# A change to a kernel

A Trainium2 kernel in raw Bass. Each change is traced through the code before it is run; then its result is given, and at the end why.

## The kernel

This version passes the check below. Parts that the changes do not touch are left out, as marked.

~~~python
from contextlib import ExitStack
import concourse.bass as bass
from concourse import mybir
F32 = mybir.dt.float32
F16 = mybir.dt.float16
BF16 = mybir.dt.bfloat16
ALU = mybir.AluOpType
ACT = mybir.ActivationFunctionType
AX_X = mybir.AxisListType.X
P = 128
D = 128
KC = 77
NH = 16
HD = D // NH
VSCALE = 1 / 8
FD = 2 * HD
# ... lines 17 to 19 left out
QC = 8
QG = P // QC
KT = KC + P - QC
# ... lines 23 to 25 left out
NE = 8
GB = 4
GT = GB * P
AH = 50
MAX_K = 6
# ... lines 31 to 33 left out
FULL = NE * (I0 // P)
HALF = P // 2
REST = I0 % P - HALF
# ... lines 37 to 42 stand in the diff
        return
    eng.wait_ge(sem, value)
def inside(n, lo, hi):
    return lo <= n < hi if isinstance(n, int) else True
def slots(eng, first, lo, hi, last, body):
    for n in range(first, lo):
# ... lines 49 to 57 left out
def layernorm_constants(nc, name, stats, mean, rstd, B, shift=None):
    with ExitStack() as ctx:
        def sb(n, w):
            return ctx.enter_context(nc.sbuf_tensor(f"{name}_{n}", [P, w], F32))
# ... lines 62 to 66 left out
            def _(act):
                act.wait_ge(step, 6)
                nc.scalar.activation(sd[:, :], var[:, :], ACT.Sqrt).then_inc(root, 1)
# ... lines 70 to 96 left out
def load_x(nc, B, x, x_all, stats):
    G = 4
    with ExitStack() as ctx:
        loaded = [ctx.enter_context(nc.semaphore(f"x_loaded{g}")) for g in range(G)]
        with nc.Block(name="load") as block:
            @block.sync
            def _(sp):
                for g in range(G):
                    own = slice(g * B // G, (g + 1) * B // G)
                    sp.dma_start(x_all[:, own, :], x[:, own, :]).then_inc(loaded[g], 16)
            @block.vector
            def _(dve):
                for g in range(G):
# ... lines 110 to 116 stand in the diff
            return ctx.enter_context(nc.sbuf_tensor("a0_" + n, s, d))
        def parts(n, s):
            return [sb(f"{n}_{k}", s, F16) for k in ("high", "low")]
        def ps(n):
            return ctx.enter_context(nc.psum_tensor("a0_" + n, [P, 512], F32))
        def sem(n):
            own_semaphores.append(nc.alloc_semaphore("a0_" + n))
            return own_semaphores[-1]
# ... lines 125 to 129 left out
        xn = [sb(f"xn{p}", [P, D]) for p in range(2)]
# ... lines 131 to 135 left out
        mixed_t = [sb(f"mixed_t{p}", [P, 2, P]) for p in range(2)]
        top = [sb(f"top{k}", [P, HQ]) for k in range(4)]
        prob = [sb(f"prob{k}", [P, HQ, KC]) for k in range(4)]
# ... lines 139 to 144 stand in the diff
        prep_ps, fin_ps = ps("prep"), ps("fin")
        weights_in, ctx_in = sem("weights_in"), [sem(f"ctx_in{p}") for p in range(2)]
        weights_ready = sem("weights_ready")
        xn_ready, xn_t, xn_copied = sem("xn_ready"), sem("xn_t"), sem("xn_copied")
# ... lines 149 to 157 left out
        LO, HI, LAST = 4, B - 4, B + 3
        WEIGHTS = [(w_rep, io["fm_w"]), (w_sign, io["fm_sign"]), (b_rep, io["fm_b"]), (b_sign, io["row_sign"]),
                   (head_mask, io["head_mask"]), (fc_b, io["fc_b"])]
        with nc.Block(name="a0") as block:
            @block.sync
            def _(sp):
# ... lines 164 to 166 left out
                def slot(n, p):
                    if inside(n, 0, B):
                        wait(sp, z_ready, n - 1)
                        sp.dma_start(xc[p][:, P:P + KC], io["ctx"][:, n, :]).then_inc(ctx_in[p], 16)
                slots(sp, 0, LO, HI, B, slot)
            @block.tensor
            def _(pe):
                def prep_turn(n, p):
                    if inside(n, 0, B):
                        pe.wait_ge(xn_ready, n + 1)
                        wait(pe, value_low, n - 1)
                        wait(pe, feat_ready, n)
                        nc.tensor.transpose(prep_ps[:, 0:P], xn[p][:, :], ident[:, :]).then_inc(xn_t, 1)
                def prep_z(n, p):
                    if inside(n, 0, B):
# ... lines 182 to 188 stand in the diff
                        mm.then_inc(z_ready, 1)
                def prep_value(n, p):
                    if inside(n, 0, B):
                        pe.wait_ge(feat_ready, min(n + 2, B) if isinstance(n, int) else n + 2)
                        for c in range(2):
                            mm = nc.tensor.transpose(prep_ps[0:KC, P * c:P * (c + 1)], feat[p][:, c, P:P + KC],
                                                     ident[:, :])
                        mm.then_inc(value_t, 1)
                def scores(n, p, c):
                    if inside(n, 0, B):
                        pe.wait_ge(kfeat_ready, 2 * n + c + 1)
                        wait(pe, shifted, 4 * n + 2 * c)
                        for r in range(2):
                            own = slice(HALF * r, HALF * (r + 1))
# ... lines 203 to 267 left out
            def _(act):
                def copy_xn(n, p):
                    if inside(n, 0, B):
                        act.wait_ge(xn_t, n + 1)
                        wait(act, z_ready, n - 1)
                        nc.scalar.activation(xc[p][:, 0:P], prep_ps[:, 0:P], ACT.Copy).then_inc(xn_copied, 1)
# ... lines 274 to 308 left out
                def normalize(n, p):
                    if inside(n, 0, B):
                        wait(act, xn_t, n - 1)
                        nc.scalar.activation(xn[p][:, :], x_all[:, n, :], ACT.Identity, bias=xn_shift[:, n, :],
                                             scale=rstd[:, n, :]).then_inc(xn_ready, 1)
                def slot(n, p):
                    o = 1 - p
                    exp(n - 1, 3)
                    copy_xn(n + 1, o)
                    normalize(n + 3, o)
# ... lines 319 to 323 left out
                    features(n + 1, o)
                    exp(n, 1)
                    high_value(n, p)
# ... lines 327 to 333 stand in the diff
                for p in range(2):
                    for k in range(2):
                        nc.gpsimd.memset(vfeat[p][k][:, :, FD:FD + 1], VSCALE * (1 - k))
                def low_prob(n):
                    if inside(n, 0, B):
                        pool.wait_ge(prob_3_whole, n + 1)
                        pool.wait_ge(prob_high, 4 * n + 4)
                        nc.gpsimd.tensor_tensor(prob_t[3][1][:, :, :], prob_3[:, :, :], prob_t[3][0][:, :, :],
                                                ALU.subtract).then_inc(prob_3_low, 1)
                def mask_keys(n, p):
                    if inside(n, 0, B):
                        pool.wait_ge(feat_ready, n + 1)
                        wait(pool, score_ready, 4 * n - 4)
                        for c in range(2):
                            nc.gpsimd.tensor_tensor(
                                kfeat[p][:, c, :, :], feat[p][:, c, P:P + KC].unsqueeze(1).broadcast_to([P, HQ, KC]),
                                own_mask[:, :].unsqueeze(2).broadcast_to([P, HQ, KC]), ALU.mult).then_inc(kfeat_ready, 1)
                def add_bias(n):
                    if inside(n, 0, B):
                        nc.gpsimd.tensor_tensor(x_all[:, n, :], x_all[:, n, :], fc_b[:, :],
                                                ALU.add).then_inc(x_biased, 1)
# ... lines 355 to 362 stand in the diff
                dve.wait_ge(weights_in, 16 * (len(WEIGHTS) + 1))
                nc.vector.tensor_tensor(
                    fm_w[:, :, :].rearrange("r c (g e) -> r (c g) e", e=HD),
                    w_rep[:, :].unsqueeze(1).broadcast_to([P, 2 * 8 * 2, HD]),
                    w_sign[:, :].unsqueeze(2).broadcast_to([P, 2 * 8 * 2, HD]), ALU.mult).then_inc(weights_ready, 1)
                nc.vector.tensor_tensor(own_mask[:, :], head_mask[:, 0:HQ], head_mask[:, HQ:2 * HQ],
                                        ALU.add).then_inc(weights_ready, 1)
                nc.vector.tensor_tensor(fm_b[:, :], b_rep[:, :], b_sign[:, :], ALU.mult).then_inc(weights_ready, 1)
                nc.vector.tensor_scalar(fc_w[:, :, :], fc_w[:, :, :], gates[:, 0:1], None,
                                        ALU.mult).then_inc(weights_ready, 1)
# ... lines 373 to 445 left out
        loaded = [ctx.enter_context(nc.semaphore(f"{name}_loaded{k}")) for k in range(len(parts))]
        high_ready = ctx.enter_context(nc.semaphore(f"{name}_high_ready"))
        stage = [ctx.enter_context(nc.sbuf_tensor(f"{name}_stage{k}", list(high.shape), F32))
                 for k, (_, high, _, _) in enumerate(parts)]
        with nc.Block(name=name) as block:
            @block.sync
            def _(sp):
                for k, (t, (src, _, _, _)) in enumerate(zip(stage, parts)):
                    sp.dma_start(t[:, :, :], src).then_inc(loaded[k], 16)
            @block.scalar
            def _(act):
                for k, (t, (_, high, _, scale)) in enumerate(zip(stage, parts)):
                    act.wait_ge(loaded[k], 16)
                    nc.scalar.activation(high, t[:, :, :], ACT.Copy, scale=scale).then_inc(high_ready, 1)
            @block.vector
            def _(dve):
                for k, (t, (_, high, low, scale)) in enumerate(zip(stage, parts)):
                    dve.wait_ge(high_ready, k + 1)
                    flat = [v.rearrange("p a b -> p (a b)") for v in (t[:, :, :], high, low)]
                    nc.vector.scalar_tensor_tensor(out=flat[2], in0=flat[0], scalar=scale, in1=flat[1],
                                                   op0=ALU.mult, op1=ALU.subtract)
def whole(t, src):
    return [(t[:, :, :], src)]
def inner_columns(t, src):
    by_expert = src[:, 0, :].rearrange("p (e i) -> p e i", e=NE)
    cuts, to = [], 0
# ... lines 472 to 475 left out
    return cuts
def inner_rows(t, src):
    s = src.rearrange("r (e c) d -> r e c d", c=C0)
    full = t[:, 0:FULL, :].rearrange("r (e k) d -> r e k d", k=2)
    half = t[:, FULL:FULL + NE // 2, :]
    cuts = [(full[0:R0, :, 0, :], s[:, :, 0, :]), (full[R0:P, :, 0, :], s[0:P - R0, :, 1, :]),
            (full[0:2 * R0 - P, :, 1, :], s[P - R0:R0, :, 1, :]), (full[2 * R0 - P:P, :, 1, :], s[0:2 * P - 2 * R0, :, 2, :])]
    for h in range(2):
        own = s[2 * P - 2 * R0:2 * P - 2 * R0 + HALF, :, 2, :].rearrange("r (e h) d -> r e h d", h=2)[:, :, h, :]
        cuts.append((half[HALF * h:HALF * (h + 1), :, :], own))
# ... lines 486 to 689 stand in the diff
            return ctx.enter_context(nc.sbuf_tensor(f"{name}_{n}", s, F32))
        probs, rank, cmp_ = sb("probs", [P, B, NE]), sb("rank", [P, B, NE]), sb("cmp", [P, B, NE])
        one, total = sb("one", [P, B]), sb("total", [P, B])
        after = sb("after", [P, NE])
        first, allowed, best = sb("first", [P, MAX_K]), sb("allowed", [P, B]), sb("best", [P, B])
        if s_dram is not None:
            by_expert, turned = sb("by_expert", [P, NE, B]), sb("turned", [P, NE * B])
            turn_ps = ctx.enter_context(nc.psum_tensor(f"{name}_turn_ps", [P, NE * B], F32))
            scores_ready, turn_ready, turn_copied, stored = (ctx.enter_context(nc.semaphore(f"{name}_{n}"))
                                                             for n in ("scores_ready", "turn", "copied", "stored"))
# ... lines 700 to 716 left out
            def _(act):
                act.wait_ge(step, 2)
                nc.scalar.activation(probs[:, :, :], probs[:, :, :], ACT.Exp).then_inc(exped, 1)
                if s_dram is not None:
                    act.wait_ge(turn_ready, 1)
                    nc.scalar.activation(turned[:, :], turn_ps[:, :], ACT.Copy).then_inc(turn_copied, 1)
            if s_dram is not None:
                @block.tensor
                def _(pe):
                    pe.wait_ge(scores_ready, 1)
                    flat = by_expert[:, :, :].rearrange("q e n -> q (e n)")
                    for c in range(NE * B // P):
                        mm = nc.tensor.transpose(turn_ps[:, P * c:P * (c + 1)], flat[:, P * c:P * (c + 1)], ident[:, :])
                    mm.then_inc(turn_ready, 1)
# ... lines 731 to 775 left out
def scored_experts(nc, name, B, x_high, x_low, x_all, s_dram, w_in, w_down, stats):
    G, M, RING, LAG, BANKS = B // GB, M0, 7, 4, 3
    with ExitStack() as ctx:
        def sb(n, s, d=F32, k=RING):
            return [ctx.enter_context(nc.sbuf_tensor(f"{name}_{n}{j}", s, d)) for j in range(k)]
        def ps(n, k):
            return [ctx.enter_context(nc.psum_tensor(f"{name}_{n}{p}", [P, GT], F32)) for p in range(k)]
        def sem(n):
            return ctx.enter_context(nc.semaphore(f"{name}_{n}"))
        act_out, hidden = sb("act_out", [P, GT]), sb("hidden", [P, GT])
        high, low = sb("high", [P, GT], F16), sb("low", [P, GT], F16)
# ... lines 787 to 789 left out
        gate_ready, up_ready, act_ready, hidden_ready = sem("gate"), sem("up"), sem("act"), sem("hidden")
        scaled, high_ready, low_ready, down_done = sem("scaled"), sem("high"), sem("low"), sem("down")
# ... lines 792 to 917 left out
def experts(nc, name, B, x_high, x_low, x_all, scores, w_in, w_down, rows, per, lag, banks, out=None, stats=None):
    G, M = B // GB, NE * per
    with ExitStack() as ctx:
        def sb(n, s, d=F32):
            return [ctx.enter_context(nc.sbuf_tensor(f"{name}_{n}{k}", s, d)) for k in range(RING)]
        def ps(n, k):
            return [ctx.enter_context(nc.psum_tensor(f"{name}_{n}{p}", [P, GT], F32)) for p in range(k)]
        def sem(n):
            return ctx.enter_context(nc.semaphore(f"{name}_{n}"))
        act_out, hidden = sb("act_out", [rows, GT]), sb("hidden", [rows, GT])
        high, low = sb("high", [rows, GT], F16), sb("low", [rows, GT], F16)
        in_ps = [ps(f"in{k}_", banks) for k in range(len(w_in))]
        y_ps = ps("y", 2)
        in_ready, act_ready, hidden_ready = sem("in_ready"), sem("act_ready"), sem("hidden_ready")
        high_ready, low_ready, down_done = sem("high_ready"), sem("low_ready"), sem("down_done")
# ... lines 933 to 1037 left out
                def _(sp):
                    def group(g):
                        sp.wait_ge(x_ready, NE * (g + 1))
                        sp.dma_start(by_group[0][:, g, :], by_group[1][:, g, :]).then_inc(x_stored, 16)
                    by_group = [t.rearrange("q (g t) d -> q g (t d)", t=GB) for t in (out, x_all[:, :, :])]
                    groups(sp, group)
                    sp.wait_ge(x_stored, 16 * G)
def relative_attention(nc, B, io, x_all, stats, mean, rstd, xn_shift, ident, gates, q_dram, r_dram):
    with ExitStack() as ctx:
        def sb(n, s, d=F32):
            return ctx.enter_context(nc.sbuf_tensor("a1_" + n, s, d))
        def parts(n, s):
            return [sb(f"{n}_{k}", s, F16) for k in ("high", "low")]
        def ps(n):
            return ctx.enter_context(nc.psum_tensor("a1_" + n, [P, 512], F32))
        def sem(n):
            return ctx.enter_context(nc.semaphore("a1_" + n))
        w_q, w_rows, w_k, w_v = (parts(n, [P, 1, D]) for n in ("w_q", "w_rows", "w_k", "w_v"))
# ... lines 1056 to 1064 left out
        w_o, w_out = sb("w_o", [P, D]), parts("w_out", [P, D])
        b_q, b_k, b_v, b_o = sb("b_q", [P, 1]), sb("b_k", [P, 1]), sb("b_v", [P, P]), sb("b_o", [P, D])
        b_rows, head_mask, high_rows = sb("b_rows", [P, D]), sb("head_mask", [P, NH]), sb("high_rows", [P, 1])
        xn = [sb(f"xn{p}", [P, D]) for p in range(2)]
        xt = [parts(f"xt{p}", [P, P]) for p in range(2)]
# ... lines 1070 to 1093 left out
        weights_in, weights_ready, bias_ready = sem("weights_in"), sem("weights_ready"), sem("bias_ready")
        w_out_high, w_out_low, table_ready = sem("w_out_high"), sem("w_out_low"), sem("table_ready")
        cleared, q_zeroed = sem("cleared"), sem("q_zeroed")
        q_out, q_in, r_out, r_in = ([sem(f"{n}{p}") for p in range(2)] for n in ("q_out", "q_in", "r_out", "r_in"))
        xn_ready, xn_t = sem("xn_ready"), sem("xn_t")
# ... lines 1099 to 1109 left out
        FIRST, LO, HI, LAST = -4, 4, B - 4, B + 4
# ... lines 1111 to 1138 left out
                def slot(n, p):
                    read_relative(n - 2, p)
                    write_queries(n + 2, p)
                    write_relative(n - 1, 1 - p)
# ... lines 1143 to 1269 left out
                def copy_xn(n, p):
                    if inside(n, 0, B):
                        act.wait_ge(xn_t, n + 1)
                        wait(act, proj_ready, n - 1)
                        nc.scalar.activation(xt[p][0][:, :], prep_ps[:, 0:P], ACT.Copy).then_inc(xt_high, 1)
# ... lines 1275 to 1294 left out
                def normalize(n, p):
                    if inside(n, 0, B):
                        wait(act, xn_t, n - 1)
                        nc.scalar.activation(xn[p][:, :], x_all[:, n, :], ACT.Identity, bias=xn_shift[:, n, :],
                                             scale=rstd[:, n, :]).then_inc(xn_ready, 1)
# ... lines 1300 to 1381 left out
                def slot(n, p):
                    o = 1 - p
                    mask_queries(n + 1, o)
                    add_relative(n - 3, o)
                    add_bias(n)
                    divide(n - 3, o)
# ... lines 1388 to 1502 left out
def flamingo_kernel(nc, io, out):
    B = io["x"].shape[1]
    with ExitStack() as ctx:
        def sb(n, s):
            return ctx.enter_context(nc.sbuf_tensor(n, s, F32))
        x_all = sb("x_all", [P, B, D])
        stats, mean, rstd = sb("stats", [P, B, 6]), sb("mean", [P, B, 1]), sb("rstd", [P, B, 1])
        xn_shift = sb("xn_shift", [P, B, 1])
        ident, gates = sb("ident", [P, P]), sb("gates", [P, 4])
        consts_in = ctx.enter_context(nc.semaphore("consts_in"))
        gates_ready = ctx.enter_context(nc.semaphore("gates_ready"))
        with nc.Block(name="consts") as block:
            @block.scalar
            def _(act):
                act.dma_start(ident[:, :], io["ident"]).then_inc(consts_in, 16)
# ... lines 1518 to 1527 stand in the diff
        with ExitStack() as layer:
            def parts(n, s):
                return [layer.enter_context(nc.sbuf_tensor(f"{n}_{k}", s, F16)) for k in ("high", "low")]
            actor = layer.enter_context(nc.sbuf_tensor("actor", [P, B // GB, GB * MAX_K], F32))
# ... lines 1532 to 1540 stand in the diff
        q_dram = [nc.dram_tensor(f"queries{p}", [QG * Q_PITCH], F16).ap() for p in range(2)]
        r_dram = [nc.dram_tensor(f"relative_values{p}", [P, D], F32).ap() for p in range(2)]
        relative_attention(nc, B, io, x_all, stats, mean, rstd, xn_shift, ident, gates, q_dram, r_dram)
        layernorm_constants(nc, "ln3", stats, mean[:, :, 0], rstd[:, :, 0], B)
        with ExitStack() as layer:
# ... lines 1546 to 1553 stand in the diff
    B = a["x"].shape[0]
    row = np.arange(P)
    tile = np.tile
    d = {}
    d["x"] = a["x"].transpose(1, 0, 2)
    d["ident"] = np.eye(P, dtype=np.float32)
    d["gates"] = tile(np.stack([a["g_xattn"][0], a["g_ffn"][0], a["g_xattn"][1], a["g_ffn"][1]])[None, :], (P, 1))
# ... lines 1561 to 1573 left out
    d["actor_b2"] = tile(a["L0_ffn_actor_b2"][None, :], (P, 1))
# ... lines 1575 to 1604 left out
    io = {k: nc.dram_tensor(f"in_{k}", v.shape, mybir.dt.from_np(v.dtype), kind="ExternalInput").ap()
          for k, v in arrays.items()}
# ... lines 1607 to 1610 left out
~~~

## The check

Each version is built for the chip and then run in the instruction-level simulator with its race detector on. The run must end, and the outputs must be finite and agree with the reference within bounds. A version can fail by a data race, a semaphore race, a deadlock, NaN or inf, wrong values, a read of memory that it has not written, or a refusal by the build. The simulator fills memory that was never written with NaN and refuses most reads of bytes that still belong to an earlier tile.

## Change 1, to the kernel above

~~~diff
--- before.py
+++ after.py
@@ -37,6 +37,8 @@
 TILES = NE + NE // 2 + 1
 I1, R1, C1 = 256, 128, 2
 WSCALE = 256.0
+ROUTER_ROW = 32
+GELU_CUBE = 0.044715
 RING = 8
 def wait(eng, sem, value):
     if isinstance(value, int) and value <= 0:
@@ -110,7 +112,7 @@
                     dve.wait_ge(loaded[g], 16)
                     for n in range(g * B // G, (g + 1) * B // G):
                         nc.vector.bn_stats(stats[:, n, :], x_all[:, n, :])
-def feature_attention(nc, B, io, x_all, stats, mean, rstd, xn_shift, ident, gates):
+def feature_attention(nc, B, io, x_all, stats, mean, rstd, xn_shift, ident, gates, weights):
     with ExitStack() as ctx:
         own_semaphores = []
         def sb(n, s, d=F32):
@@ -139,6 +141,13 @@
         prob_t = [parts(f"prob_t{k}", [KC, HQ, P]) for k in range(4)]
         prob_3 = sb("prob_3", [KC, HQ, P])
         rden = [sb(f"rden{p}", [P, NH]) for p in range(2)]
+        stage = [sb(f"stage{k}", list(high.shape)) for k, (_, high, _, _) in enumerate(weights)]
+        stage_cuts = [cut(t, src) for t, (src, _, _, cut) in zip(stage, weights)]
+        stage_in = [sem(f"stage{k}_in") for k in range(len(weights))]
+        split = [[t[:, :, :].rearrange("p a b -> p (a b)").rearrange("p (g w) -> p g w", g=B - 8) for t in (t32, high, low)]
+                 for t32, (_, high, low, _) in zip(stage, weights)]
+        piece_scaled, piece_high = sem("piece_scaled"), sem("piece_high")
+        wscale = sb("wscale", [P, 1])
         score_ps = [ps(f"score{k}") for k in range(2)]
         trans_ps = [ps(f"trans{k}") for k in range(2)]
         mix_ps = [ps(f"mix{p}") for p in range(2)]
@@ -182,7 +191,7 @@
                         pe.wait_ge(xn_copied, n + 1)
                         pe.wait_ge(ctx_in[p], (n - p) * 8 + 16)
                         if isinstance(n, int) and n == 0:
-                            pe.wait_ge(weights_ready, 5)
+                            pe.wait_ge(weights_ready, 6)
                         for c in range(2):
                             mm = nc.tensor.matmul(prep_ps[:, 256 * c:256 * c + P + KC], fm_w[:, c, :], xc[p][:, :],
                                                   start=True, stop=True)
@@ -327,7 +336,10 @@
                     high_prob(n, 0)
                     high_prob(n, 1)
                     exp(n, 2)
-                act.wait_ge(weights_ready, 5)
+                for arrived, cuts in zip(stage_in, stage_cuts):
+                    for dst, src in cuts:
+                        act.dma_start(dst, src).then_inc(arrived, 16)
+                act.wait_ge(weights_ready, 6)
                 slots(act, -3, LO, HI, LAST, slot)
             @block.gpsimd
             def _(pool):
@@ -355,8 +367,23 @@
                 def slot(n, p):
                     low_prob(n - 1)
                     mask_keys(n + 1, 1 - p)
+                    if not isinstance(n, int):
+                        split_weights(n - LO)
                     add_bias(n)
-                pool.wait_ge(weights_ready, 5)
+                def split_weights(g):
+                    for k, (t32, high, low) in enumerate(split):
+                        pool.wait_ge(stage_in[k], 16 * len(stage_cuts[k]))
+                        nc.gpsimd.tensor_tensor(t32[:, g, :], t32[:, g, :],
+                                                wscale[:, :].broadcast_to(list(t32[:, 0, :].shape)),
+                                                ALU.mult).then_inc(piece_scaled, 1)
+                    pool.wait_ge(piece_scaled, 3 * g + 3)
+                    for t32, high, low in split:
+                        nc.gpsimd.tensor_copy(high[:, g, :], t32[:, g, :]).then_inc(piece_high, 1)
+                    pool.wait_ge(piece_high, 3 * g + 3)
+                    for t32, high, low in split:
+                        nc.gpsimd.tensor_tensor(low[:, g, :], t32[:, g, :], high[:, g, :], ALU.subtract)
+                nc.gpsimd.memset(wscale[:, :], WSCALE).then_inc(weights_ready, 1)
+                pool.wait_ge(weights_ready, 6)
                 slots(pool, -1, LO, HI, LAST, slot)
             @block.vector
             def _(dve):
@@ -486,204 +513,238 @@
     for e in range(NE):
         cuts.append((t[REST * e:REST * (e + 1), M0 - 1, :], s[R0 - REST:R0, e, 2, :]))
     return cuts
-def router(nc, name, B, io, x_all, mean, rstd, ident, x_high, x_low, logits, weights, actor=None):
-    G = B // GB
+def stacked_router(nc, name, B, io, x_all, mean, rstd, ident, x_high, x_low, logits, stack, weights, actor=None):
+    G, ROWS = B // GB, P // stack
+    S, TURN, XT = G // stack, 4, 2 * stack
+    OUT = MAX_K + NE if actor else P
     with ExitStack() as ctx:
         def sb(n, s):
             return ctx.enter_context(nc.sbuf_tensor(f"{name}_{n}", s, F32))
-        def ps(n):
-            return [ctx.enter_context(nc.psum_tensor(f"{name}_{n}{p}", [P, GT], F32)) for p in range(2)]
+        def ps(n, k):
+            return [ctx.enter_context(nc.psum_tensor(f"{name}_{n}{p}", [P, GT], F32)) for p in range(k)]
         def sem(n):
             return ctx.enter_context(nc.semaphore(f"{name}_{n}"))
-        w_router = sb("w_router", [P, NE])
+        w_rows = sb("w_rows", [P, ROWS])
         xn = [sb(f"xn{p}", [P, GB, D]) for p in range(2)]
-        xt = [sb(f"xt{p}", [P, GT]) for p in range(2)]
-        turn_ps, logit_ps = ps("turn_ps"), ps("logit_ps")
-        weights_in = sem("weights_in")
-        xn_ready, turned, xt_ready = sem("xn_ready"), sem("turned"), sem("xt_ready")
+        xt = [sb(f"xt{p}", [P, GT]) for p in range(XT)]
+        rows = [sb(f"rows{p}", [P, GT]) for p in range(2)]
+        turn_ps, rows_ps, out_ps = ps("turn_ps", TURN), ps("rows_ps", 2), ps("out_ps", 2)
+        cleared, loaded = sem("cleared"), sem("loaded")
+        xn_by_dve, xn_by_pool, turned, xt_ready = sem("xn_by_dve"), sem("xn_by_pool"), sem("turned"), sem("xt_ready")
         high_ready, low_ready = sem("high_ready"), sem("low_ready")
-        logits_ready, logits_copied = sem("logits_ready"), sem("logits_copied")
-        loads = [(w_router, io[name + "_router"])]
+        rows_ps_ready, rows_ready = sem("rows_ps_ready"), sem("rows_ready")
+        out_ready, out_copied = sem("out_ready"), sem("out_copied")
+        if actor:
+            bias, tanh_scale, half = sb("bias", [P, 1]), sb("tanh_scale", [P, 1]), sb("half", [P, 1])
+            w_out, b_out = sb("w_out", [P, stack * OUT]), sb("b_out", [P, MAX_K])
+            pre = [sb(f"pre{p}", [P, GT]) for p in range(2)]
+            cube = [sb(f"cube{p}", [P, GT]) for p in range(2)]
+            pre_ready, cube_ready, tanh_ready = sem("pre_ready"), sem("cube_ready"), sem("tanh_ready")
+            filled, halved = sem("filled"), sem("halved")
+            first = ROUTER_ROW
+            pieces = [(slice(0, first), slice(0, first)), (slice(first, AH), slice(first + NE, AH + NE))]
+            loads = [(w_rows[:, first:first + NE], io[name + "_router"]), (b_out[:, :], io["actor_b2"])]
+            for own, to in pieces:
+                loads.append((w_rows[:, to], io["actor_w1"][:, own]))
+            for j in range(stack):
+                for own, to in pieces:
+                    to = slice(ROWS * j + to.start, ROWS * j + to.stop)
+                    loads.append((bias[to, :], io["actor_b1"][own, :]))
+                    loads.append((w_out[to, OUT * j:OUT * j + MAX_K], io["actor_w2"][own, :]))
+                own = slice(ROWS * j + first, ROWS * j + first + NE)
+                loads.append((w_out[own, OUT * j + MAX_K:OUT * (j + 1)], io["ident"][0:NE, 0:NE]))
+        else:
+            loads = [(w_rows[:, 0:NE], io[name + "_router"])]
         stage = [sb(f"stage{k}", list(high.shape)) for k, (_, high, _, _) in enumerate(weights)]
-        pieces = [[t[:, :, :].rearrange("p a b -> p (a b)").rearrange("p (g w) -> p g w", g=G) for t in (t32, high, low)]
-                  for t32, (_, high, low, _) in zip(stage, weights)]
+        split = [[t[:, :, :].rearrange("p a b -> p (a b)").rearrange("p (g w) -> p g w", g=G) for t in (t32, high, low)]
+                 for t32, (_, high, low, _) in zip(stage, weights)]
         stage_cuts = [cut(t, src) for t, (src, _, _, cut) in zip(stage, weights)]
         stage_in = [sem(f"stage{k}_in") for k in range(len(weights))]
         weights_high = sem("weights_high")
-        if actor:
-            w1, b1 = sb("w1", [P, AH]), sb("b1", [AH, 1])
-            w2, b2 = sb("w2", [AH, MAX_K]), sb("b2", [P, MAX_K])
-            pre = [sb(f"pre{p}", [AH, GT]) for p in range(2)]
-            cube = [sb(f"cube{p}", [AH, GT]) for p in range(2)]
-            hidden = [sb(f"hidden{p}", [AH, GT]) for p in range(2)]
-            hidden_ps, actor_ps = ps("hidden_ps"), ps("actor_ps")
-            loads += [(w1, io["actor_w1"]), (b1, io["actor_b1"]), (w2, io["actor_w2"]), (b2, io["actor_b2"])]
-            w2_halved, pre_ps_ready, pre_ready = sem("w2_halved"), sem("pre_ps_ready"), sem("pre_ready")
-            square_ready, factor_ready, cube_ready = sem("square_ready"), sem("factor_ready"), sem("cube_ready")
-            tanh_ready, hidden_ready = sem("tanh_ready"), sem("hidden_ready")
-            actor_ready, actor_copied = sem("actor_ready"), sem("actor_copied")
+        def by_pool(g):
+            return (0, 1) if g % 2 == 0 else (0, 1, 2)
         with nc.Block(name=name) as block:
             @block.sync
             def _(sp):
+                sp.wait_ge(cleared, 4 if actor else 1)
                 for t, src in loads:
-                    sp.dma_start(t[:, :], src).then_inc(weights_in, 16)
+                    sp.dma_start(t, src).then_inc(loaded, 16)
                 for arrived, cuts in zip(stage_in, stage_cuts):
                     for dst, src in cuts:
                         sp.dma_start(dst, src).then_inc(arrived, 16)
-            LO, HI, LAST = 4, G - 2, G + 3
+            @block.gpsimd
+            def _(pool):
+                nc.gpsimd.memset(w_rows[:, :], 0.0).then_inc(cleared, 1)
+                if actor:
+                    nc.gpsimd.memset(w_out[:, :], 0.0).then_inc(cleared, 1)
+                    nc.gpsimd.memset(bias[:, :], 0.0).then_inc(cleared, 1)
+                def normalize(g):
+                    if inside(g, 0, G):
+                        wait(pool, turned, g - 1)
+                        for t in by_pool(g):
+                            n = GB * g + t
+                            last = nc.gpsimd.tensor_scalar(xn[g % 2][:, t, :], x_all[:, n, :], mean[:, n, :],
+                                                           rstd[:, n, :], ALU.subtract, ALU.mult)
+                        last.then_inc(xn_by_pool, 1)
+                for g in range(G):
+                    normalize(g)
             @block.vector
             def _(dve):
-                dve.wait_ge(weights_in, 16 * len(loads))
-                if actor:
-                    nc.vector.tensor_scalar(w2[:, :], w2[:, :], 0.5, None, ALU.mult).then_inc(w2_halved, 1)
-                def normalize(g, p):
+                def normalize(g):
                     if inside(g, 0, G):
                         wait(dve, turned, g - 1)
                         for t in range(GB):
-                            n = GB * g + t
-                            last = nc.vector.tensor_scalar(xn[p][:, t, :], x_all[:, n, :], mean[:, n, :], rstd[:, n, :],
-                                                           ALU.subtract, ALU.mult)
-                        last.then_inc(xn_ready, 1)
-                def high_part(g, p):
+                            if t not in by_pool(g):
+                                n = GB * g + t
+                                last = nc.vector.tensor_scalar(xn[g % 2][:, t, :], x_all[:, n, :], mean[:, n, :],
+                                                               rstd[:, n, :], ALU.subtract, ALU.mult)
+                        last.then_inc(xn_by_dve, 1)
+                def low_part(g):
                     if inside(g, 0, G):
-                        dve.wait_ge(xt_ready, g + 1)
-                        nc.vector.tensor_copy(x_high[:, g, :], xt[p][:, :]).then_inc(high_ready, 1)
-                def square(g, p):
-                    if actor and inside(g, 0, G):
-                        dve.wait_ge(pre_ready, g + 1)
-                        wait(dve, hidden_ready, g - 1)
-                        nc.vector.tensor_tensor(cube[p][:, :], pre[p][:, :], pre[p][:, :],
-                                                ALU.mult).then_inc(square_ready, 1)
-                def gelu_factor(g, p):
-                    if actor and inside(g, 0, G):
-                        dve.wait_ge(square_ready, g + 1)
-                        nc.vector.tensor_scalar(cube[p][:, :], cube[p][:, :], 0.044715, 1.0, ALU.mult,
-                                                ALU.add).then_inc(factor_ready, 1)
-                def gelu(g, p):
-                    if actor and inside(g, 0, G):
-                        dve.wait_ge(tanh_ready, g + 1)
-                        wait(dve, actor_ready, g - 1)
-                        nc.vector.scalar_tensor_tensor(out=hidden[p][:, :], in0=cube[p][:, :], scalar=1.0,
-                                                       in1=pre[p][:, :], op0=ALU.add,
-                                                       op1=ALU.mult).then_inc(hidden_ready, 1)
-                def copy_logits(g, p):
-                    if inside(g, 0, G):
-                        dve.wait_ge(logits_ready, g + 1)
-                        nc.vector.tensor_copy(logits[:, g, :], logit_ps[p][:, 0:GB * NE]).then_inc(logits_copied, 1)
-                def copy_actor(g, p):
-                    if actor and inside(g, 0, G):
-                        dve.wait_ge(actor_ready, g + 1)
-                        nc.vector.tensor_tensor(
-                            actor[:, g, :].rearrange("q (t k) -> q t k", t=GB),
-                            actor_ps[p][:, 0:GB * MAX_K].rearrange("q (t k) -> q t k", t=GB),
-                            b2[:, :].unsqueeze(1).broadcast_to([P, GB, MAX_K]), ALU.add).then_inc(actor_copied, 1)
+                        dve.wait_ge(high_ready, g + 1)
+                        nc.vector.tensor_tensor(x_low[:, g, :], turn_ps[g % TURN][:, :], x_high[:, g, :],
+                                                ALU.subtract).then_inc(low_ready, 1)
                 def low_weights(g):
-                    if inside(g, 0, G):
+                    if weights and inside(g, 0, G):
                         dve.wait_ge(weights_high, g + 1)
-                        for t32, high, low in pieces:
+                        for t32, high, low in split:
                             nc.vector.scalar_tensor_tensor(out=low[:, g, :], in0=t32[:, g, :], scalar=WSCALE,
                                                            in1=high[:, g, :], op0=ALU.mult, op1=ALU.subtract)
-                def slot(g, p):
-                    o = 1 - p
-                    normalize(g + 2, p)
-                    high_part(g + 1, o)
-                    copy_actor(g - 3, o)
-                    gelu(g - 1, o)
-                    square(g, p)
-                    copy_logits(g, p)
-                    gelu_factor(g, p)
-                    low_weights(g - 1)
-                slots(dve, -2, LO, HI, LAST, slot)
+                def cubed(s):
+                    if actor and inside(s, 0, S):
+                        dve.wait_ge(pre_ready, s + 1)
+                        nc.vector.scalar_tensor_tensor(out=cube[s % 2][:, :], in0=cube[s % 2][:, :],
+                                                       scalar=1.0 / GELU_CUBE, in1=pre[s % 2][:, :], op0=ALU.add,
+                                                       op1=ALU.mult).then_inc(cube_ready, 1)
+                def gelu(s):
+                    if actor and inside(s, 0, S):
+                        dve.wait_ge(tanh_ready, s + 1)
+                        wait(dve, out_ready, s - 1)
+                        nc.vector.scalar_tensor_tensor(out=rows[s % 2][:, :], in0=cube[s % 2][:, :], scalar=1.0,
+                                                       in1=pre[s % 2][:, :], op0=ALU.add,
+                                                       op1=ALU.mult).then_inc(rows_ready, 1)
+                def copy_out(s):
+                    if inside(s, 0, S):
+                        dve.wait_ge(out_ready, s + 1)
+                        own = slice(stack * s, stack * (s + 1))
+                        to = logits[:, own, :].rearrange("q j (t e) -> q j t e", t=GB)
+                        if actor:
+                            by_group = out_ps[s % 2][:, 0:GB * stack * OUT].rearrange("q (t j r) -> q j t r", t=GB, j=stack)
+                            nc.vector.tensor_copy(to, by_group[:, :, :, MAX_K:OUT])
+                            nc.vector.tensor_tensor(
+                                actor[:, own, :].rearrange("q j (t k) -> q j t k", t=GB), by_group[:, :, :, 0:MAX_K],
+                                b_out[:, :].unsqueeze(1).unsqueeze(1).broadcast_to([P, stack, GB, MAX_K]),
+                                ALU.add).then_inc(out_copied, 1)
+                        else:
+                            by_group = out_ps[s % 2][:, :].rearrange("q (t j r) -> q j t r", t=GB, j=stack)
+                            nc.vector.tensor_copy(to, by_group[:, :, :, 0:NE]).then_inc(out_copied, 1)
+                if actor:
+                    nc.vector.memset(tanh_scale[:, :], GELU_CUBE * (2.0 / 3.141592653589793) ** 0.5).then_inc(filled, 1)
+                    nc.vector.memset(half[:, :], 0.5).then_inc(filled, 1)
+                    dve.wait_ge(filled, 2)
+                    for j in range(stack):
+                        own = slice(ROWS * j + ROUTER_ROW, ROWS * j + ROUTER_ROW + NE)
+                        nc.vector.memset(tanh_scale[own, :], 0.0)
+                        last = nc.vector.memset(half[own, :], 1.0)
+                    last.then_inc(cleared, 1)
+                for g in range(stack):
+                    normalize(g)
+                if actor:
+                    dve.wait_ge(loaded, 16 * len(loads))
+                    dve.wait_ge(cleared, 4)
+                    nc.vector.tensor_scalar(w_out[:, :], w_out[:, :], half[:, 0:1], None, ALU.mult).then_inc(halved, 1)
+                for s in range(-1, S + 1):
+                    for j in range(stack):
+                        normalize(stack * (s + 2) + j)
+                        low_part(stack * (s + 1) + j)
+                        if j == 0:
+                            cubed(s)
+                        low_weights(stack * s + j)
+                    gelu(s)
+                    copy_out(s - 1 if actor else s)
             @block.tensor
             def _(pe):
-                pe.wait_ge(weights_in, 16 * len(loads))
+                def turn(g):
+                    if inside(g, 0, G):
+                        pe.wait_ge(xn_by_dve, g + 1)
+                        pe.wait_ge(xn_by_pool, g + 1)
+                        wait(pe, xt_ready, g - TURN + 1)
+                        wait(pe, low_ready, g - TURN + 1)
+                        for t in range(GB):
+                            mm = nc.tensor.transpose(turn_ps[g % TURN][:, P * t:P * (t + 1)], xn[g % 2][:, t, :], ident[:, :])
+                        mm.then_inc(turned, 1)
+                def project(s):
+                    if inside(s, 0, S):
+                        pe.wait_ge(xt_ready, stack * (s + 1))
+                        wait(pe, pre_ready if actor else rows_ready, s - 1)
+                        for j in range(stack):
+                            mm = nc.tensor.matmul(rows_ps[s % 2][ROWS * j:ROWS * (j + 1), :], w_rows[:, :],
+                                                  xt[(stack * s + j) % XT][:, :], start=True, stop=True)
+                        mm.then_inc(rows_ps_ready, 1)
+                def by_token(s):
+                    if inside(s, 0, S):
+                        pe.wait_ge(rows_ready, s + 1)
+                        wait(pe, out_copied, s - 1)
+                        for t in range(GB):
+                            own = rows[s % 2][:, P * t:P * (t + 1)]
+                            if actor:
+                                mm = nc.tensor.matmul(out_ps[s % 2][:, stack * OUT * t:stack * OUT * (t + 1)], own,
+                                                      w_out[:, :], start=True, stop=True)
+                            else:
+                                mm = nc.tensor.transpose(out_ps[s % 2][:, OUT * t:OUT * (t + 1)], own, ident[:, :])
+                        mm.then_inc(out_ready, 1)
+                pe.wait_ge(loaded, 16 * len(loads))
                 if actor:
-                    pe.wait_ge(w2_halved, 1)
-                def turn(g, p):
-                    if inside(g, 0, G):
-                        pe.wait_ge(xn_ready, g + 1)
-                        wait(pe, xt_ready, g - 1)
-                        for t in range(GB):
-                            mm = nc.tensor.transpose(turn_ps[p][:, P * t:P * (t + 1)], xn[p][:, t, :], ident[:, :])
-                        mm.then_inc(turned, 1)
-                def actor_hidden(g, p):
-                    if actor and inside(g, 0, G):
-                        pe.wait_ge(xt_ready, g + 1)
-                        wait(pe, pre_ready, g - 1)
-                        nc.tensor.matmul(hidden_ps[p][0:AH, :], w1[:, :], xt[p][:, :],
-                                         start=True, stop=True).then_inc(pre_ps_ready, 1)
-                def route(g, p):
-                    if inside(g, 0, G):
-                        pe.wait_ge(xt_ready, g + 1)
-                        wait(pe, logits_copied, g - 1)
-                        for t in range(GB):
-                            mm = nc.tensor.matmul(logit_ps[p][:, NE * t:NE * (t + 1)], xt[p][:, P * t:P * (t + 1)],
-                                                  w_router[:, :], start=True, stop=True)
-                        mm.then_inc(logits_ready, 1)
-                def actor_out(g, p):
-                    if actor and inside(g, 0, G):
-                        pe.wait_ge(hidden_ready, g + 1)
-                        wait(pe, actor_copied, g - 1)
-                        for t in range(GB):
-                            mm = nc.tensor.matmul(actor_ps[p][:, MAX_K * t:MAX_K * (t + 1)],
-                                                  hidden[p][:, P * t:P * (t + 1)], w2[:, :], start=True, stop=True)
-                        mm.then_inc(actor_ready, 1)
-                def slot(g, p):
-                    o = 1 - p
-                    actor_hidden(g, p)
-                    turn(g + 1, o)
-                    actor_out(g - 2, p)
-                    route(g, p)
-                slots(pe, -1, LO, HI, LAST, slot)
+                    pe.wait_ge(halved, 1)
+                for s in range(-1, S + 1):
+                    turn(stack * (s + 1))
+                    project(s)
+                    by_token(s - 1)
+                    for j in range(1, stack):
+                        turn(stack * (s + 1) + j)
             @block.scalar
             def _(act):
-                act.wait_ge(weights_in, 16 * len(loads))
-                def copy_xn(g, p):
+                def copy_xn(g):
                     if inside(g, 0, G):
                         act.wait_ge(turned, g + 1)
-                        wait(act, low_ready, g - 1)
-                        wait(act, logits_ready, g - 1)
-                        nc.scalar.activation(xt[p][:, :], turn_ps[p][:, :], ACT.Copy).then_inc(xt_ready, 1)
-                def pre_activation(g, p):
-                    if actor and inside(g, 0, G):
-                        act.wait_ge(pre_ps_ready, g + 1)
-                        wait(act, hidden_ready, g - 1)
-                        nc.scalar.activation(pre[p][:, :], hidden_ps[p][0:AH, :], ACT.Identity,
-                                             bias=b1[:, 0:1]).then_inc(pre_ready, 1)
-                def tanh(g, p):
-                    if actor and inside(g, 0, G):
-                        act.wait_ge(cube_ready, g + 1)
-                        nc.scalar.activation(cube[p][:, :], cube[p][:, :], ACT.Tanh,
-                                             scale=(2.0 / 3.141592653589793) ** 0.5).then_inc(tanh_ready, 1)
+                        wait(act, rows_ps_ready, g // stack - 1)
+                        nc.scalar.activation(xt[g % XT][:, :], turn_ps[g % TURN][:, :], ACT.Copy).then_inc(xt_ready, 1)
+                        nc.scalar.activation(x_high[:, g, :], turn_ps[g % TURN][:, :], ACT.Copy).then_inc(high_ready, 1)
+                def pre_activation(s):
+                    if actor and inside(s, 0, S):
+                        act.wait_ge(rows_ps_ready, s + 1)
+                        wait(act, rows_ready, s - 1)
+                        nc.scalar.activation(cube[s % 2][:, :], rows_ps[s % 2][:, :], ACT.Square, bias=bias[:, 0:1])
+                        nc.scalar.activation(pre[s % 2][:, :], rows_ps[s % 2][:, :], ACT.Identity,
+                                             bias=bias[:, 0:1]).then_inc(pre_ready, 1)
+                def tanh(s):
+                    if actor and inside(s, 0, S):
+                        act.wait_ge(cube_ready, s + 1)
+                        nc.scalar.activation(cube[s % 2][:, :], cube[s % 2][:, :], ACT.Tanh,
+                                             scale=tanh_scale[:, 0:1]).then_inc(tanh_ready, 1)
+                def copy_rows(s):
+                    if not actor and inside(s, 0, S):
+                        act.wait_ge(rows_ps_ready, s + 1)
+                        wait(act, out_ready, s - 1)
+                        nc.scalar.activation(rows[s % 2][:, :], rows_ps[s % 2][:, :], ACT.Copy).then_inc(rows_ready, 1)
                 def high_weights(g):
-                    if inside(g, 0, G):
-                        for arrived, cuts, (t32, high, _) in zip(stage_in, stage_cuts, pieces):
+                    if weights and inside(g, 0, G):
+                        for arrived, cuts, (t32, high, _) in zip(stage_in, stage_cuts, split):
                             act.wait_ge(arrived, 16 * len(cuts))
                             last = nc.scalar.activation(high[:, g, :], t32[:, g, :], ACT.Copy, scale=WSCALE)
                         last.then_inc(weights_high, 1)
-                def slot(g, p):
-                    o = 1 - p
-                    copy_xn(g + 1, o)
-                    pre_activation(g, p)
-                    tanh(g - 1, o)
-                    high_weights(g)
-                slots(act, -1, LO, HI, LAST, slot)
-            @block.gpsimd
-            def _(pool):
-                def low_part(g, p):
-                    if inside(g, 0, G):
-                        pool.wait_ge(high_ready, g + 1)
-                        nc.gpsimd.tensor_tensor(x_low[:, g, :], xt[p][:, :], x_high[:, g, :],
-                                                ALU.subtract).then_inc(low_ready, 1)
-                def cubed(g, p):
-                    if actor and inside(g, 0, G):
-                        pool.wait_ge(factor_ready, g + 1)
-                        nc.gpsimd.tensor_tensor(cube[p][:, :], cube[p][:, :], pre[p][:, :],
-                                                ALU.mult).then_inc(cube_ready, 1)
-                def slot(g, p):
-                    low_part(g + 1, 1 - p)
-                    cubed(g, p)
-                slots(pool, -1, LO, HI, LAST, slot)
+                if actor:
+                    act.wait_ge(cleared, 4)
+                act.wait_ge(loaded, 16 * len(loads))
+                for s in range(-1, S + 1):
+                    copy_xn(stack * (s + 1))
+                    copy_rows(s)
+                    pre_activation(s)
+                    for j in range(1, stack):
+                        copy_xn(stack * (s + 1) + j)
+                    for j in range(stack):
+                        high_weights(stack * s + j)
+                    tanh(s)
 def expert_scores(nc, name, B, io, logits, actor, scores, gate, ident=None, s_dram=None):
     with ExitStack() as ctx:
         def sb(n, s):
@@ -1518,10 +1579,6 @@
                 act.dma_start(gates[:, :], io["gates"]).then_inc(consts_in, 16)
                 act.wait_ge(consts_in, 32)
                 nc.scalar.activation(gates[:, :], gates[:, :], ACT.Tanh).then_inc(gates_ready, 1)
-        load_x(nc, B, io["x"], x_all, stats)
-        layernorm_constants(nc, "ln0", stats, mean[:, :, 0], rstd[:, :, 0], B, xn_shift[:, :, 0])
-        feature_attention(nc, B, io, x_all, stats, mean, rstd, xn_shift, ident, gates)
-        layernorm_constants(nc, "ln1", stats, mean[:, :, 0], rstd[:, :, 0], B)
         x_high = ctx.enter_context(nc.sbuf_tensor("x_high", [P, B // GB, GT], F16))
         x_low = ctx.enter_context(nc.sbuf_tensor("x_low", [P, B // GB, GT], F16))
         logits, scores = sb("logits", [P, B // GB, GB * NE]), sb("scores", [P, B, NE, 1])
@@ -1532,9 +1589,13 @@
             w_gate, w_up = parts("w_gate", [P, 1, NE * I0]), parts("w_up", [P, 1, NE * I0])
             w_down = parts("w_down", [P, M0, D])
             s_dram = nc.dram_tensor("expert_shares", [NE, B * P], F32).ap()
-            router(nc, "r0", B, io, x_all, mean, rstd, ident, x_high, x_low, logits,
-                   [(io["gate_w"], *w_gate, inner_columns), (io["up_w"], *w_up, inner_columns),
-                    (io["down_w"], *w_down, inner_rows)], actor)
+            load_x(nc, B, io["x"], x_all, stats)
+            layernorm_constants(nc, "ln0", stats, mean[:, :, 0], rstd[:, :, 0], B, xn_shift[:, :, 0])
+            feature_attention(nc, B, io, x_all, stats, mean, rstd, xn_shift, ident, gates,
+                              [(io["gate_w"], *w_gate, inner_columns), (io["up_w"], *w_up, inner_columns),
+                               (io["down_w"], *w_down, inner_rows)])
+            layernorm_constants(nc, "ln1", stats, mean[:, :, 0], rstd[:, :, 0], B)
+            stacked_router(nc, "r0", B, io, x_all, mean, rstd, ident, x_high, x_low, logits, 2, [], actor)
             expert_scores(nc, "e0", B, io, logits, actor, scores, gates[:, 1:2], ident, s_dram)
             scored_experts(nc, "f0", B, x_high, x_low, x_all, s_dram, [w_gate, w_up], w_down, stats)
         layernorm_constants(nc, "ln2", stats, mean[:, :, 0], rstd[:, :, 0], B, xn_shift[:, :, 0])
@@ -1546,8 +1607,8 @@
             def parts(n, s):
                 return [layer.enter_context(nc.sbuf_tensor(f"{n}_{k}", s, F16)) for k in ("high", "low")]
             w1, w2 = parts("w1", [P, 1, NE * I1]), parts("w2", [R1, NE * C1, D])
-            router(nc, "r1", B, io, x_all, mean, rstd, ident, x_high, x_low, logits,
-                   [(io["w1"], *w1, whole), (io["w2"], *w2, whole)])
+            stacked_router(nc, "r1", B, io, x_all, mean, rstd, ident, x_high, x_low, logits, 4,
+                           [(io["w1"], *w1, whole), (io["w2"], *w2, whole)])
             expert_scores(nc, "e1", B, io, logits, None, scores, gates[:, 3:4])
             experts(nc, "f1", B, x_high, x_low, x_all, scores, [w1], w2, R1, C1, 4, 4, out=out)
 def _layout(np, a):
~~~

### Trace

1. Hunks in order.
   - Constants `ROUTER_ROW = 32` and `GELU_CUBE`.
   - `feature_attention` takes `weights` and allocates `stage`, `split`, `stage_in`, `piece_scaled`, `piece_high` and `wscale`.
   - The total of `weights_ready` goes from 5 to 6 on PE, ACT and Pool.
   - ACT issues the stage DMAs. Pool gains `split_weights` and a memset of `wscale`.
   - `router` becomes `stacked_router`, with four `turn_ps`, two `rows_ps`, two `out_ps`, and new `rows`, `w_out`, `half`, `tanh_scale` and semaphores.
   - `load_x` through `ln1` move inside the layer that owns `w_gate`, `w_up` and `w_down`. Both calls change (stack 2, stack 4).

2. Does `split` divide evenly? The cuts in `inner_rows` force I0 = 3·R0 = 320 + REST, and `REST * (e + 1)` must stay within 128 rows, so REST ≤ 16. REST = 16 gives I0 = 336 and NE·I0 = 2688, the same as 21·128. Stack 4 and GB = 4 need B to be a multiple of 16, and `turn_ps` of NE·B fp32 in one bank needs B ≤ 64. 2688/24 = 112 (B = 32) and 2688/56 = 48 (B = 64). I0 and B are not printed; these values are consistent.

3. Trips of `split_weights`: it runs only where n is not an int, from LO = 4 to HI = B-4, so g = 0 .. B-9, which is B-8 pieces. The body of `slots` is left out; its arguments fit this.
   - Trip 0 waits for all of `stage_in`, scales three pieces, waits for 3, copies, waits for 3, subtracts.
   - Trip 5 waits for 18 in both places.
   - Every increment of these two semaphores comes from Pool, and each wait asks for all issued so far. The Trainium skill warns that Pool cores are not ordered between instructions; here the waits stand between the dependent steps and each core stays on its own partitions.
   - `high` = fp16(256·w) and `low` = 256·w - `high`, as before. The Block end closes the last `low`.

4. `weights_ready`: Pool adds the sixth increment early, in no order with the DVE ones. A wait below 6 would be ambiguous. The printed waits on PE, ACT and Pool all ask for 6. Four DVE increments are printed; the fifth, and any DVE wait on this semaphore, lie in lines left out. Nothing printed waits at an intermediate value.

5. Space. New in `a0`: three stages of 10752 B = 32256 B. The layer adds six fp16 parts of 5376 B = 32256 B. At B = 64, `x_all` 32768, `x_high` + `x_low` 32768, logits, scores, actor and statistics about 8 KiB: near 138 KB. Attention buffers: prob 4928, prob_t 8192, prob_3 2048, plus kfeat, feat and others. The sum cannot be formed from the printed lines, but room up to about 208 KiB remains even at B = 64, and B = 32 is easy.

6. PSUM of the router: 4 + 2 + 2 = 8 banks, all of them, once `a0` has left its context. Outputs at `ROWS * j` start at 0 and 64 (M = 64), or 0, 32, 64 and 96 (M = 32): legal column tiles. `start=True` clears only the written quadrants, so stacked groups do not disturb each other.

7. Initialisation, stack 2. Columns: 0:32 actor, 32:40 router, 40:58 actor, 58:64 zero. Pool gives `cleared` 3 and DVE gives 1; SP waits for 4 before the loads. `loads` has 2 + 2 + 2·5 = 14 entries, and every wait asks for the whole 224. DVE memsets at partitions 32 and 96 follow `wait_ge(filled, 2)`. ACT waits for `cleared` 4 before it reads `tanh_scale`. PE waits for `halved`. Could unused rows hold NaN? `w_rows`, `bias` and `w_out` are zeroed first, so rows 58:64 give zero.

8. Arithmetic. cube = (x² + 1/c)·x; times c·√(2/π) gives √(2/π)(x + c·x³). Then (tanh + 1)·x times 0.5·w2 is GELU. Router rows: scale 0, tanh 0, rows = logit, identity weight times 1.0. `w_out` columns 14j..14j+13 match `"q (t j r) -> q j t r"`. Stack 4: transpose column 128t + 32j + r, and r < 8 is the logit. `by_group` has three free dimensions; ordinary strides.

9. Reuse in `turn_ps`: turn(4) waits for `xt_ready` 1 and `low_ready` 1. `low_part(0)` reads after `high_ready` 1, which follows both ACT reads of that bank, so ACT and DVE never meet in it. `xt`: copy_xn(g) waits for `rows_ps_ready` ≥ g//stack - 1, which is exactly project(g//stack - 2). `xn`: both writers wait for `turned` ≥ g-1, and PE waits for both counts. `rows_ps`, `out_ps`, `rows`, `pre` and `cube` each wait on the consumer two trips back.

10. Deadlock, stack 2.
   - DVE does normalize(0), (1), then `halved`; PE turns 0 and 1.
   - s = 0: PE turn(2), project(0), turn(3). ACT copy_xn(2), pre_activation(0), copy_xn(3), tanh(0). DVE normalize(4) needs turned 3, cubed(0) needs pre_ready 1, normalize(5) needs turned 4, gelu(0). Each is met.
   - s = 1: PE by_token(0) needs rows_ready 1, given by gelu(0), before turn(5); DVE normalize(7) needs turned 6. Met.
   - s = S: by_token(S-1), then copy_out(S-1).

11. Deadlock, stack 4.
   - The prelude normalize(3) needs turned 2; PE has no need of DVE beyond `xn`.
   - s = -1: normalize(7) needs turned 6; turn(5) needs xt_ready 4 (through project(0)) and low_ready 2, both available.
   - s = 0: `low_weights(0)` waits for ACT to finish copy_xn(7), which needs turned 8; turn(7) needs low_ready 4 and xn_by_dve 8, both given at s = -1. Then normalize(11) needs turned 10: turn(9) needs low_ready 6, by_token(0) needs rows_ready 1. Met.
   - copy_out(0) needs by_token(0) in PE trip 1. The last trip has guards only. The chain runs through.

12. Operand legality: Pool touches only SBUF. `low_part` has one PSUM input. Two-input DVE operations start on partition 0 throughout.

13. Weighing: no printed line gives a fault. The riskiest new access is DVE reading `turn_ps` beside ACT and PE, closed by `dve.wait_ge(high_ready, g + 1)` and `wait(pe, low_ready, g - TURN + 1)`. The remaining risks are a hidden DVE wait on `weights_ready` and the SBUF total. The forecast is that the version will pass.

Verdict before the run: it passes the check (chance of passing: 77 in 100).

### Result

The version passed the check. It also gave the right result on a Trainium2 chip.

## Why change 1 passed

A near version failed with a data race:

~~~text
RaceCondition: Single-core race (core 0)
WRITE(r0_tanh_scale) without proper synchronization with prior op WRITE(r0_tanh_scale) which is DVE instruction #1119, but this WRITE is only synchronized with DVE instructions through #1118.
Prior Instruction I-2666 : DVE Memset out=[dt.float32@r0_tanh_scale_set:[[1, 128], [1, 1]]] mode=Const constant=1024598649 
Current Instruction I-2668 : DVE Memset out=[dt.float32@r0_tanh_scale_set+32:[[1, 8], [1, 1]]] mode=Const constant=0 
~~~

From that version to this one:

~~~diff
--- before.py
+++ after.py
@@ -540,5 +540,6 @@
             pre = [sb(f"pre{p}", [P, GT]) for p in range(2)]
             cube = [sb(f"cube{p}", [P, GT]) for p in range(2)]
-            pre_ready, cube_ready, tanh_ready, halved = sem("pre_ready"), sem("cube_ready"), sem("tanh_ready"), sem("halved")
+            pre_ready, cube_ready, tanh_ready = sem("pre_ready"), sem("cube_ready"), sem("tanh_ready")
+            filled, halved = sem("filled"), sem("halved")
             first = ROUTER_ROW
             pieces = [(slice(0, first), slice(0, first)), (slice(first, AH), slice(first + NE, AH + NE))]
@@ -639,6 +640,7 @@
                             nc.vector.tensor_copy(to, by_group[:, :, :, 0:NE]).then_inc(out_copied, 1)
                 if actor:
-                    nc.vector.memset(tanh_scale[:, :], GELU_CUBE * (2.0 / 3.141592653589793) ** 0.5)
-                    nc.vector.memset(half[:, :], 0.5)
+                    nc.vector.memset(tanh_scale[:, :], GELU_CUBE * (2.0 / 3.141592653589793) ** 0.5).then_inc(filled, 1)
+                    nc.vector.memset(half[:, :], 0.5).then_inc(filled, 1)
+                    dve.wait_ge(filled, 2)
                     for j in range(stack):
                         own = slice(ROWS * j + ROUTER_ROW, ROWS * j + ROUTER_ROW + NE)
~~~

The place that could most easily have broken is the actor setup on the DVE queue. `tanh_scale` and `half` are filled on all 128 partitions. Eight router rows of each are then overwritten for each of two stacked groups, at partitions 32 to 39 and 96 to 103. The second writes overlap the first.

Both fills carry `.then_inc(filled, 1)`. No other instruction increments `filled`, so `dve.wait_ge(filled, 2)` can pass only after both have completed.

The near version lacked these increments and the wait. Its message names the pair: I-2666 fills `r0_tanh_scale` over 128 partitions, and I-2668 writes 0 to 8 partitions from 32. The second write was synchronized only through #1118, while the first is #1119. The fill and overwrite of `half` likely had the same fault; the message does not name them.

The deciding rule comes from the message: queue position alone does not order two overlapping writes on DVE. The Trainium skill (VectorE: DVE Perf Modes) says that DRAIN does not make a same-engine read after a write safe. The near version on a chip: not run.

Later readers are covered too. `last.then_inc(cleared, 1)` supplies the fourth count. ACT waits with `act.wait_ge(cleared, 4)`, and DVE waits with `dve.wait_ge(cleared, 4)` before it reads `half`.

The trace in hindsight. The forecast was right. Step 7 decided the point shown by the near version: it put the overwrites at partitions 32 and 96 after `wait_ge(filled, 2)`, though it did not spell out the overlap with the fills. One remark in step 11 is false as written: "The last trip has guards only" holds for DVE and ACT at stack 4, but in its last trip, s = S, PE still runs by_token(S-1), and DVE's copy_out(S-1), in its trip S-1, waits for it. The chain still runs through, so the forecast is unaffected. The recount agrees on 14 loads and 224, 8 PSUM banks, 32256 B of stages, and the waits in steps 9 to 11.

Step 2 inferred I0 and B. Step 3 assumed the body of `slots`. Step 4 left open the fifth DVE increment and any hidden wait on `weights_ready`. Step 5 could not form the full space sum. The pass settles that the build found space and that the check met no semaphore race there; it does not reveal the unseen lines.

To carry over. When a change fills a whole buffer and then overwrites part of it on the DVE queue, check that a wait that covers the fill, or an explicit drain, stands on that queue before the overlapping write.
